# A change to a kernel

A Trainium2 kernel in Tile for eight cores. Each change is traced through the code before it is run; then its result is given, and at the end why.

## The inputs

From the reference program:

~~~python
kernel_name = 'mk_prb_d1_jaxref_r8_00089e'
~~~

The reference program's inputs, by name, type and shape, before any split over the cores:

~~~text
L0_attn_hidden_states: bfloat16 [4, 1024, 256]
L0_attn_W_in: bfloat16 [256, 4640]
L0_attn_b_in: bfloat16 [4640]
L0_attn_conv_w: bfloat16 [2560, 4]
L0_attn_conv_b: bfloat16 [2560]
L0_attn_A_log: bfloat16 [32]
L0_attn_D_param: bfloat16 [32]
L0_attn_dt_bias: bfloat16 [32]
L0_attn_norm_w: bfloat16 [2048]
L0_attn_W_out: bfloat16 [2048, 256]
L0_attn_b_out: bfloat16 [256]
L0_attn_mup_vector: bfloat16 [4640]
L0_ffn_W_router: bfloat16 [8, 256]
L0_ffn_W_sgate: bfloat16 [1, 256]
L0_ffn_Ws_gate_up: bfloat16 [256, 1408]
L0_ffn_Ws_down: bfloat16 [704, 256]
L0_ffn_We_gate_up: bfloat16 [8, 256, 352]
L0_ffn_We_down: bfloat16 [8, 176, 256]
~~~

## The kernel

This version passes the check below. Parts that the changes do not touch are left out, as marked.

~~~python
import ml_dtypes
import numpy as np
from concourse import bass, mybir
from concourse.libnrt import (
    PhysicalAddress,
    get_dma_mask_from_physical,
    logical_to_physical_core_id,
)
ACT = mybir.ActivationFunctionType
OP = mybir.AluOpType
BF = mybir.dt.bfloat16
F32 = mybir.dt.float32
AX = mybir.AxisListType
NT = 4
T = 512
NJ = 20
NH = 32
NF = 17
BIG = 30000.0
LN88 = 4.4773368
K_SEG = 117
def input_shard_spec():
    return {"L0_attn_hidden_states": (("core_a", "core_b"), None, None)}
def _consts():
    p = np.arange(128)
    ident = np.eye(128, dtype=np.float32)
    same = (p[:, None] // 64) == (p[None, :] // 64)
    upto = (same & (p[:, None] <= p[None, :])).astype(np.float32)
    after = (same & (p[:, None] > p[None, :])).astype(np.float32)
    ind = [np.repeat((p // 64 == c).astype(np.float32)[:, None], 128, 1) for c in (0, 1)]
    mean = np.zeros((128, 8, 8), np.float32)
    rows = np.zeros((128, 8, 128), np.float32)
    for gi in range(8):
        mean[:, gi, gi] = 1.0 / 256
        rows[gi, gi, :] = 1.0
    mean, rows = mean.reshape(128, 64), rows.reshape(128, 1024)
    ones = np.ones((128, 128), np.float32)
    id32 = (p[:, None] % 32 == np.arange(32)[None, :]).astype(np.float32)
    eye64 = (p[:, None] % 64 == np.arange(64)[None, :]).astype(np.float32)
# ... lines 40 to 42 left out
    for sp in range(3):
        for c in range(2):
            vc[:, 111 + sp * 2 + c] = (p // 64) == c
    small = np.concatenate([ident, upto, after, ind[0], ind[1], ones, id32, eye64, vc, mean, rows], 1)
    r = np.zeros((128, 1024), np.float32)
    col = np.arange(1024)
    for sp in range(3):
        for h in range(16):
            r[sp * 16 + h] = (col // 64) == h
# ... lines 52 to 54 left out
def _peer(arm, rank):
    base = arm.logical - arm.logical % 8
    pa = PhysicalAddress.from_phys(
        logical_to_physical_core_id(base + rank, arm.node_id_4), node_id=arm.node_id_4
    )
    return pa, get_dma_mask_from_physical(arm.pa.phys, pa.phys)
def kernel(tc, ins, outs):
    nc = tc.nc
    ins = {k: t[tuple(slice(None) for _ in t.shape)] for k, t in ins.items()}
    out = outs[0][:, :, :]
    x_in = ins["L0_attn_hidden_states"]
    w_in = ins["L0_attn_W_in"]
# ... lines 67 to 73 left out
    def open_pool(**kw):
        cm = kw.pop("kind")(**kw)
        pool = cm.__enter__()
# ... lines 77 to 79 left out
    wk = open_pool(kind=tc.sbuf_pool, name="wk", bufs=2)
# ... lines 81 to 83 left out
    dr = open_pool(kind=tc.tile_pool, name="dr", bufs=1, space=bass.MemoryType.DRAM)
    def S(shape, dt, name, tag=None):
        return sb.tile(shape, dt, name=name, tag=tag or name)
    def PB(name, dt=F32, shape=(128, 512)):
        return mmp.tile(list(shape), dt, name=name, tag="mm")
    def BIGP(name):
        return big.tile([128, 4, 512], F32, name=name, tag="big")
# ... lines 91 to 93 left out
    x_sb = S([128, NT, 256], BF, "x_sb")
    nc.sync.dma_start(
        out=x_sb[:], in_=x_in[0, bass.ds(half * T, T), :].rearrange("(i p) d -> p i d", p=128)
    )
    xh = S([3, 256], BF, "xh")
    nc.scalar.dma_start(out=xh[:], in_=x_in[0, 509:512, :])
    par = S([128, 1], F32, "par")
    nc.sync.dma_start(out=par[:], in_=par_dram[bass.ds(half, 1), :].rearrange("a p -> p a"))
    cst = S([128, small_np.shape[1]], BF, "cst")
    nc.scalar.dma_start(out=cst[:], in_=small_dram[:, :])
    ident = cst[:, 0:128]
    upto = cst[:, 128:256]
    after = cst[:, 256:384]
    ind = [cst[:, 384:512], cst[:, 512:640]]
    ones = cst[:, 640:768]
    id32 = cst[:, 768:800]
    eye64 = cst[:, 800:864]
    vconst = cst[:, 864:992]
# ... lines 112 to 118 stand in the diff
    nc.scalar.dma_start(out=vr[0:36, :], in_=ins["L0_attn_b_in"][0:4608].rearrange("(j p) -> j p", p=128))
    nc.scalar.dma_start(out=vr[36:72, :], in_=ins["L0_attn_mup_vector"][0:4608].rearrange("(j p) -> j p", p=128))
    nc.scalar.dma_start(out=vr[72:88, :], in_=ins["L0_attn_norm_w"].rearrange("(j p) -> j p", p=128))
    cw = S([NJ, 512], BF, "cw")
    nc.scalar.dma_start(out=cw[:], in_=ins["L0_attn_conv_w"].rearrange("(j p) k -> j (p k)", p=128))
    cb = S([128, NJ, 32], BF, "cb")
    cbv = ins["L0_attn_conv_b"].rearrange("(j r q) -> r j q", r=4, q=32)
    for r in range(4):
        nc.scalar.dma_start(out=cb[32 * r : 32 * r + 1, :, :], in_=cbv[r : r + 1, :, :])
    for q in range(4):
        nc.sync.dma_start(
            out=winx[:, :, q * 512 : q * 512 + 512], in_=wv[:, :, 2048 + q * 512 : 2560 + q * 512]
        )
    hv = S([128, 5, 32], BF, "hv")
    for n, ap in enumerate(
        (
            ins["L0_attn_b_in"][4608:4640],
            ins["L0_attn_mup_vector"][4608:4640],
            ins["L0_attn_dt_bias"],
            ins["L0_attn_A_log"],
            ins["L0_attn_D_param"],
        )
    ):
        nc.scalar.dma_start(out=hv[:, n, :], in_=ap.partition_broadcast(128))
    wr = S([9, 256], BF, "wr")
    nc.scalar.dma_start(out=wr[0:8, :], in_=ins["L0_ffn_W_router"][:, :])
    nc.scalar.dma_start(out=wr[8:9, :], in_=ins["L0_ffn_W_sgate"][:, :])
    bo = S([128, 256], BF, "bo")
    nc.scalar.dma_start(out=bo[:], in_=ins["L0_attn_b_out"].partition_broadcast(128))
    wgu = S([128, 2, 2, 2112], BF, "wgu", "B")
    wg, wu = wgu[:, 0], wgu[:, 1]
    we = ins["L0_ffn_We_gate_up"]
    wsv = ins["L0_ffn_Ws_gate_up"]
    for k in range(2):
        ks = slice(k * 128, (k + 1) * 128)
        for dst, c0, s0 in ((wg, 0, 0), (wu, 176, 704)):
            nc.sync.dma_start(
                out=dst[:, k, 0:1408].rearrange("p (e c) -> p e c", e=8),
                in_=we[:, ks, c0 : c0 + 176].rearrange("e p c -> p e c"),
            )
            nc.sync.dma_start(out=dst[:, k, 1408:2112], in_=wsv[ks, s0 : s0 + 704])
    wd = S([128, NF, 256], BF, "wd")
    nc.sync.dma_start(
        out=wd[:, 0:11, :], in_=ins["L0_ffn_We_down"].flatten_outer_dims().rearrange("(j p) d -> p j d", p=128)
    )
    nc.sync.dma_start(
        out=wd[:, 11:16, :], in_=ins["L0_ffn_Ws_down"][0:640, :].rearrange("(j p) d -> p j d", p=128)
    )
    nc.sync.dma_start(out=wd[0:64, 16, :], in_=ins["L0_ffn_Ws_down"][640:704, :])
    for q in range(2):
        nc.sync.dma_start(out=winz[:, :, q * 1024 : (q + 1) * 1024], in_=wv[:, :, q * 1024 : (q + 1) * 1024])
    rrs = [S([128, 2, 1024], BF, "rr%d" % n) for n in range(2)]
# ... lines 171 to 216 stand in the diff
        pe.transpose(tw[:, k, :], cwk[:, k, :], ident[0:NJ, 0:NJ])
    wconv = S([128, NJ, 4], F32, "wconv")
    v.tensor_tensor(
        wconv[:].rearrange("p j k -> p k j"), tw[:], mup[:, 16:36].unsqueeze(1).broadcast_to([128, 4, NJ]), OP.mult
# ... lines 221 to 238 stand in the diff
            pe.matmul(
                dps[:, i, :],
                xnT[:, k, i * 128 : (i + 1) * 128],
                winx[:, k, 2560:2592],
# ... lines 243 to 275 stand in the diff
            pe.matmul(
                sums[:, m, :],
                mat,
                las[:, n].rearrange("p i h -> p (i h)"),
                start=(n == 0),
                stop=(n == 2),
# ... lines 282 to 340 stand in the diff
        for src in (xnT, xnTl):
            for k in range(2):
                pe.matmul(
                    rps[:, i, :],
                    src[:, k, i * 128 : (i + 1) * 128],
                    wrT[:, k, 0:9],
# ... lines 347 to 356 left out
    v.tensor_tensor(ex[:, :, 0:8], lg[:, :, 0:8], mx[:, :, 0:1].broadcast_to([128, NT, 8]), OP.subtract)
    v.tensor_scalar(ex[:, :, 8:9], lg[:, :, 8:9], -1.0, 80.0, OP.mult, OP.min)
    a.activation(ex[:], ex[:], ACT.Exp)
    sm = S([128, NT, 2], F32, "sm")
    v.tensor_reduce(sm[:, :, 0:1], ex[:, :, 0:8], AX.X, OP.add)
    v.tensor_scalar(sm[:, :, 1:2], ex[:, :, 8:9], 1.0, None, OP.add)
    v.reciprocal(sm[:], sm[:])
    cwt = S([128, NT, 10], BF, "cwt")
    msk = S([128, NT, 8], F32, "msk")
    v.tensor_tensor(msk[:], lg[:, :, 0:8], mx[:, :, 1:2].broadcast_to([128, NT, 8]), OP.is_ge)
# ... lines 367 to 372 stand in the diff
    cwT = S([9, NT, 128], BF, "cwT")
    v.tensor_copy(cwT[:], cwp[:])
    scr2 = dr.tile([9, T], BF, name="scr2")
    nc.sync.dma_start(out=scr2[:], in_=cwT[:].rearrange("e i t -> e (i t)"))
    def gate_rows(j):
        t = cbp_pool.tile([128, T], BF, name="cbc", tag="cbc")
        q = j * 128
        end = min(q + 128, 2112)
        while q < end:
            e = min(q // 176, 8)
            nxt = end if e == 8 else min(end, (e + 1) * 176)
            nc.sync.dma_start(
                out=t[q - j * 128 : nxt - j * 128, :], in_=scr2[e, :].partition_broadcast(nxt - q)
# ... lines 386 to 478 stand in the diff
            x_tok[:, i, 16:18, :].rearrange("p j (g s) -> p (j g) s", g=4).unsqueeze(2).broadcast_to([128, 8, 4, 32]),
            wdec[:, i].rearrange("p (g r) -> p g r", r=4).unsqueeze(3).broadcast_to([128, 8, 4, 32]),
            OP.mult,
        )
        sp = [PB("sp0"), PB("sp1")]
        for gi in range(8):
            for r in range(4):
                h = gi * 4 + r
                for c in range(2):
                    pe.matmul(
                        sp[c][32 * r : 32 * r + 32, gi * 64 : gi * 64 + 64],
                        bw[64 * c : 64 * c + 64, gi, r, :],
                        x_tok[64 * c : 64 * c + 64, i, h // 2, (h % 2) * 64 : (h % 2) * 64 + 64],
# ... lines 492 to 499 stand in the diff
            t0 = i * 128 + c * 64
            for gh in range(2):
                for r in range(4):
                    rs = slice(32 * r, 32 * r + 32)
                    col = (i * 2 + gh) * 64
                    pe.matmul(
                        cbp[64 * c : 64 * c + 64, r, col : col + 64],
                        bc_ch[rs, gh, t0 : t0 + 64],
                        bc_ch[rs, 2 + gh, t0 : t0 + 64],
                        start=True,
                        stop=True,
                    )
    cbm = S([128, NT, 2, 4, 64], BF, "cbm")
    for i in range(NT):
        v.tensor_copy(
# ... lines 515 to 563 stand in the diff
            pe.matmul(
# ... lines 565 to 689 stand in the diff
~~~

## The check

Each version is built for the chip and then run in the instruction-level simulator with its race detector on. The run must end, and the outputs must be finite and agree with the reference within bounds. A version can fail by a data race, a semaphore race, a deadlock, NaN or inf, wrong values, a read of memory that it has not written, or a refusal by the build. The simulator fills memory that was never written with NaN and refuses most reads of bytes that still belong to an earlier tile. Tile gives a tile its slot at its first write; tiles of one tag take their slots in the order in which the code first writes them, while other ready work may be reordered; a deadlock over slots is found when the kernel is built.

## Change 1, to the kernel above

~~~diff
--- before.py
+++ after.py
@@ -112,7 +112,7 @@
     mean = cst[:, 992:1056].rearrange("p (a b) -> p a b", a=8)
     rows = cst[0:8, 1056:2080].rearrange("p (a b) -> p a b", a=8)
     winx = S([128, 2, 2592], BF, "winx", "D")
-    winz = S([128, 2, 2048], BF, "winz")
+    winz = S([128, 2, 2048], BF, "winz", "Z")
     wv = w_in.rearrange("(k p) c -> p k c", p=128)
     nc.sync.dma_start(out=winx[:, :, 2048:2592], in_=wv[:, :, 4096:4640])
     vr = S([88, 128], BF, "vr")
@@ -171,46 +171,41 @@
     for n in range(2):
         for hf in range(2):
             nc.sync.dma_start(out=rrs[n][:, hf, :], in_=r_dram[:, :])
-    mhalf = S([128, 128], F32, "mhalf")
-    g.memset(mhalf[:], -0.5)
-    def norm_rows(dst_hi, dst_lo, src, np_, nm):
-        st = wk.tile([np_, 6], F32, name="st" + nm, tag="st" + nm)
-        mv = wk.tile([np_, 2], F32, name="mv" + nm, tag="mv" + nm)
-        xn = wk.tile([np_, 256], F32, name="xn" + nm, tag="xn" + nm)
-        v.bn_stats(st[:], src)
-        v.bn_aggr(mv[:], st[:])
-        v.tensor_scalar(mv[:, 1:2], mv[:, 1:2], 1e-5, None, OP.add)
-        g.tensor_tensor(mv[:, 1:2], mv[:, 1:2], mhalf[0:np_, 0:1], OP.pow)
-        v.tensor_scalar(xn[:], src, mv[:, 0:1], mv[:, 1:2], OP.subtract, OP.mult)
-        v.tensor_copy(dst_hi, xn[:])
-        if dst_lo is not None:
-            v.tensor_sub(dst_lo, xn[:], dst_hi)
+    mv = S([128, 5, 2], F32, "mv")
+    g.memset(mv[:], 1.0)
+    eps = S([128, 1], F32, "eps")
+    g.memset(eps[:], 1e-5)
+    rstd = S([128, 5], F32, "rstd")
+    xnh = S([3, 256], BF, "xnh")
     xn_b = wk.tile([128, 2, NT, 256], BF, name="xn_b", tag="gt")
     xn_hi, xn_lo = xn_b[:, 0], xn_b[:, 1]
     xnT = S([128, 2, T], BF, "xnT")
     xnTl = wk.tile([128, 2, T], BF, name="xnTl", tag="rb")
-    xnh = S([3, 256], BF, "xnh")
     xnTh = S([128, 2, 4], BF, "xnTh")
-    for i in range(NT):
-        norm_rows(xn_hi[:, i, :], xn_lo[:, i, :], x_sb[:, i, :], 128, "a")
-    norm_rows(xnh[:], None, xh[:], 3, "h")
-    tp = PB("tp_hi", BF, (128, 2, T))
-    for k in range(2):
-        for i in range(NT):
-            pe.transpose(tp[:, k, i * 128 : (i + 1) * 128], xn_hi[:, i, k * 128 : (k + 1) * 128], ident)
-    v.tensor_copy(xnT[:], tp[:])
-    tph = PB("tp_h", BF, (128, 2, 4))
-    for k in range(2):
-        pe.transpose(tph[:, k, 0:3], xnh[:, k * 128 : (k + 1) * 128], ident[0:3, 0:3])
-    v.tensor_copy(xnTh[:, :, 0:3], tph[:, :, 0:3])
+    srcs = [x_sb[:, i, :] for i in range(NT)] + [xh[:]]
+    for i, src in enumerate(srcs):
+        n = src.shape[0]
+        st = wk.tile([n, 6], F32, name="bst", tag="bst%d" % n)
+        v.bn_stats(st[:], src)
+        v.bn_aggr(mv[0:n, i, :], st[:])
+    a.activation(rstd[:], mv[:, :, 1], ACT.Sqrt, bias=eps[:, 0:1])
+    v.reciprocal(rstd[:], rstd[:])
+    for i in range(NT):
+        v.tensor_scalar(xn_hi[:, i, :], x_sb[:, i, :], mv[:, i, 0:1], rstd[:, i : i + 1], OP.subtract, OP.mult)
+    v.tensor_scalar(xnh[:], xh[:], mv[0:3, 4, 0:1], rstd[0:3, 4:5], OP.subtract, OP.mult)
+    xf = wk.tile([128, NT, 256], F32, name="xf", tag="sq")
+    for i in range(NT):
+        g.tensor_scalar(xf[:, i, :], x_sb[:, i, :], mv[:, i, 0:1], rstd[:, i : i + 1], OP.subtract, OP.mult)
+    g.tensor_tensor(xn_lo, xf[:], xn_hi, OP.subtract)
+    order_eng = {mybir.EngineType.PE, mybir.EngineType.Activation}
+    man = tc.manual_schedule(engines=order_eng)
+    man.__enter__()
     vecs = S([128, 88], F32, "vecs")
     tv = PB("tv", BF, (128, 88))
     pe.transpose(tv[:], vr[:], ident[0:88, 0:88])
     v.tensor_copy(vecs[:], tv[:])
-    b_c = lambda j: vecs[:, j : j + 1]
     mup = vecs[:, 36:72]
-    bz = S([128, 16], F32, "bz")
-    v.tensor_mul(bz[:], vecs[:, 0:16], mup[:, 0:16])
+    bx = vecs[:, 16:36]
     tw = PB("tw", BF, (128, 4, NJ))
     cwk = cw[:].rearrange("j (p k) -> j k p", k=4)
     for k in range(4):
@@ -221,18 +216,42 @@
     )
     diag = S([128, NJ * 4, 32], BF, "diag", "C")
     wcf = wconv[:].rearrange("p j k -> p (j k)")
-    for c0 in (0, 40):
-        v.tensor_tensor(
-            diag[:, c0 : c0 + 40, :],
-            id32.unsqueeze(1).broadcast_to([128, 40, 32]),
-            wcf[:, c0 : c0 + 40].unsqueeze(2).broadcast_to([128, 40, 32]),
+    for eng, c0, c1 in ((v, 64, 80), (g, 0, 32), (g, 32, 64)):
+        eng.tensor_tensor(
+            diag[:, c0:c1, :],
+            id32.unsqueeze(1).broadcast_to([128, c1 - c0, 32]),
+            wcf[:, c0:c1].unsqueeze(2).broadcast_to([128, c1 - c0, 32]),
             OP.mult,
         )
+    tp = PB("tp_hi", BF, (128, 2, T))
+    for i in range(NT):
+        for k in range(2):
+            pe.transpose(tp[:, k, i * 128 : (i + 1) * 128], xn_hi[:, i, k * 128 : (k + 1) * 128], ident)
+    v.tensor_copy(xnT[:, 0, :], tp[:, 0, :])
+    a.copy(xnT[:, 1, :], tp[:, 1, :])
+    tph = PB("tp_h", BF, (128, 2, 4))
+    for k in range(2):
+        pe.transpose(tph[:, k, 0:3], xnh[:, k * 128 : (k + 1) * 128], ident[0:3, 0:3])
+    v.tensor_copy(xnTh[:, :, 0:3], tph[:, :, 0:3])
     twr = PB("twr", BF, (128, 2, 10))
     for k in range(2):
         pe.transpose(twr[:, k, 0:9], wr[:, k * 128 : (k + 1) * 128], ident[0:9, 0:9])
     wrT = S([128, 2, 10], BF, "wrT")
     v.tensor_copy(wrT[:, :, 0:9], twr[:, :, 0:9])
+    bz = S([128, 16], F32, "bz")
+    v.tensor_mul(bz[:], vecs[:, 0:16], mup[:, 0:16])
+    xp = S([128, NJ, 516], BF, "xp", "A")
+    x_tok = S([128, NT, NJ, 128], BF, "x_tok")
+    def in_proj(j, on_act):
+        ps = PB("inx")
+        for k in range(2):
+            pe.matmul(ps[:], winx[:, k, j * 128 : (j + 1) * 128], xnT[:, k, :], start=(k == 0), stop=(k == 1))
+        if on_act:
+            a.activation(xp[:, j, 4:516], ps[:], ACT.Identity, bias=bx[:, j : j + 1])
+        else:
+            v.tensor_scalar(xp[:, j, 4:516], ps[:], bx[:, j : j + 1], None, OP.add)
+    for j in (16, 17, 18, 19):
+        in_proj(j, j % 2)
     dps = PB("dps", F32, (128, NT, 32))
     for i in range(NT):
         for k in range(2):
@@ -243,33 +262,52 @@
                 start=(k == 0),
                 stop=(k == 1),
             )
-    hb = S([128, 2, 32], F32, "hb")
-    v.tensor_tensor(hb[:, 0, :], hv[:, 0, :], hv[:, 1, :], OP.mult)
-    v.tensor_tensor(hb[:, 0, :], hb[:, 0, :], hv[:, 2, :], OP.add)
+    hb = S([128, 32], F32, "hb")
+    v.tensor_tensor(hb[:], hv[:, 0, :], hv[:, 1, :], OP.mult)
+    v.tensor_tensor(hb[:], hb[:], hv[:, 2, :], OP.add)
     dt = S([128, NT, 32], F32, "dt")
     bch = lambda ap: ap.unsqueeze(1).broadcast_to([128, NT, 32])
     v.tensor_tensor(dt[:], dps[:], bch(hv[:, 1, :]), OP.mult)
-    v.tensor_tensor(dt[:], dt[:], bch(hb[:, 0, :]), OP.add)
+    v.tensor_tensor(dt[:], dt[:], bch(hb[:]), OP.add)
     a.activation(dt[:], dt[:], ACT.Softplus)
     lnd = S([128, NT, 32], F32, "lnd")
     v.tensor_scalar(lnd[:], dt[:], 1e-37, None, OP.max)
+    in_proj(0, 0)
+    in_proj(1, 1)
     a.activation(lnd[:], lnd[:], ACT.Ln)
     la = S([128, NT, 32], F32, "la")
     v.tensor_tensor(la[:], lnd[:], bch(hv[:, 3, :]), OP.add)
     v.tensor_scalar(la[:], la[:], LN88, None, OP.min)
+    in_proj(2, 0)
+    in_proj(3, 1)
     a.activation(la[:], la[:], ACT.Exp)
     v.tensor_scalar(la[:], la[:], -1.0, None, OP.mult)
-    def split3(src, dsts, nm):
+    def split3(src, dsts, nm, shape):
         rem = src
         for n, d in enumerate(dsts):
             v.tensor_copy(d, rem)
             if n < 2:
                 nr = wk.tile([128, 128], F32, name="rem" + nm, tag="rem")
-                nrv = nr[:].rearrange("p (i h) -> p i h", i=NT)
+                nrv = nr[:].rearrange("p (i h) -> p i h", i=shape)
                 v.tensor_sub(nrv, rem, d)
                 rem = nrv
     las = S([128, 3, NT, 32], BF, "las")
-    split3(la[:], [las[:, n] for n in range(3)], "a")
+    split3(la[:], [las[:, n] for n in range(3)], "a", NT)
+    for j in range(4, 16):
+        in_proj(j, j % 2)
+    halo = PB("halo", F32, (128, NJ, 4))
+    for j in range(NJ):
+        for k in range(2):
+            pe.matmul(
+                halo[:, j, 0:3],
+                winx[:, k, j * 128 : (j + 1) * 128],
+                xnTh[:, k, 0:3],
+                start=(k == 0),
+                stop=(k == 1),
+            )
+    hal = S([128, NJ, 3], F32, "hal")
+    v.tensor_tensor(hal[:], halo[:, :, 0:3], bx.unsqueeze(2).broadcast_to([128, NJ, 3]), OP.add)
+    v.tensor_scalar(xp[:, :, 1:4], hal[:], par[:, 0:1], None, OP.mult)
     sums = PB("sums", F32, (128, 4, 128))
     for m, mat in enumerate((upto, after, ind[0], ind[1])):
         for n in range(3):
@@ -282,59 +320,11 @@
             )
     esum = S([128, 4, NT, 32], F32, "esum")
     a.activation(esum[:].rearrange("p m i h -> p m (i h)"), sums[:], ACT.Exp)
-    cum = S([128, NT, 32], F32, "cum")
-    v.tensor_copy(cum[:].rearrange("p i h -> p (i h)"), sums[:, 0, :])
-    wdec = S([128, NT, 32], BF, "wdec")
-    v.tensor_tensor(wdec[:], esum[:, 1], dt[:], OP.mult)
-    dec = S([128, 2, NT, 8], F32, "dec")
-    for r in range(4):
-        v.tensor_copy(
-            dec[32 * r : 32 * r + 32],
-            esum[32 * r : 32 * r + 32, 2:4].rearrange("p c i (g r) -> p c i g r", r=4)[:, :, :, :, r],
-        )
-    vt = S([128, NT, 32], F32, "vt")
-    v.tensor_sub(vt[:], lnd[:], cum[:])
-    vpad = wk.tile([128, NT, 2, 128], BF, name="vpad", tag="rb")
-    v.tensor_copy(
-        vpad[:].rearrange("p i f c -> p (i f) c"), vconst.unsqueeze(1).broadcast_to([128, 2 * NT, 128])
-    )
-    rem = vt[:].rearrange("p i (f h) -> p (i f) h", f=2)
-    vpv = vpad[:].rearrange("p i f c -> p (i f) c")
-    for n in range(3):
-        d = vpv[:, :, n * 16 : (n + 1) * 16]
-        v.tensor_copy(d, rem)
-        if n < 2:
-            nr = wk.tile([128, 128], F32, name="remv", tag="rem")
-            nrv = nr[:].rearrange("p (i h) -> p i h", i=8)
-            v.tensor_sub(nrv, rem, d)
-            rem = nrv
-    cs = S([128, NT, 3, 32], BF, "cs")
-    split3(cum[:], [cs[:, :, n, :] for n in range(3)], "c")
-    lps = PB("lps", BF, (128, 8, 128))
-    for u in range(8):
-        pe.transpose(lps[:, u, :], vpv[:, u, :], ident)
-    lt = S([128, 8, 128], BF, "lt")
-    v.tensor_copy(lt[:], lps[:])
-    cps = PB("cps", BF, (96, NT, 128))
-    for i in range(NT):
-        pe.transpose(cps[:, i, :], cs[:, i].rearrange("p n h -> p (n h)"), ident)
-    cumT = S([96, NT, 128], BF, "cumT")
-    v.tensor_copy(cumT[:], cps[:])
-    scr = dr.tile([3, 32, NT, 2, 64], BF, name="scr")
-    nc.sync.dma_start(out=scr[:].rearrange("n h i c t -> (n h) i (c t)"), in_=cumT[:])
-    def seg_rows(i):
-        for n in range(3):
-            nc.sync.dma_start(
-                out=rrs[i % 2][111 + 2 * n : 113 + 2 * n].rearrange("c f (h t) -> c (f h) t", t=64),
-                in_=scr[n, :, i].rearrange("h c t -> c h t"),
-            )
-    seg_rows(0)
-    seg_rows(1)
     tpl = PB("tp_lo", BF, (128, 2, T))
     for k in range(2):
         for i in range(NT):
             pe.transpose(tpl[:, k, i * 128 : (i + 1) * 128], xn_lo[:, i, k * 128 : (k + 1) * 128], ident)
-    a.copy(xnTl[:], tpl[:])
+    v.tensor_copy(xnTl[:], tpl[:])
     rps = PB("rps", F32, (128, NT, 9))
     for i in range(NT):
         n = 0
@@ -367,6 +357,73 @@
     v.tensor_mul(msk[:], msk[:], ex[:, :, 0:8])
     v.tensor_tensor(cwt[:, :, 0:8], msk[:], sm[:, :, 0:1].broadcast_to([128, NT, 8]), OP.mult)
     v.tensor_copy(cwt[:, :, 8:9], sm[:, :, 1:2])
+    wdec = S([128, NT, 32], BF, "wdec")
+    v.tensor_tensor(wdec[:], esum[:, 1], dt[:], OP.mult)
+    dec = S([128, 8, 8], F32, "dec")
+    for r in range(4):
+        v.tensor_copy(
+            dec[32 * r : 32 * r + 32].rearrange("p (i c) g -> p c i g", c=2),
+            esum[32 * r : 32 * r + 32, 2:4].rearrange("p c i (g r) -> p c i g r", r=4)[:, :, :, :, r],
+        )
+    pfin = S([128, 8, 8], F32, "pfin")
+    g.memset(pfin[:, 7, :], 1.0)
+    for n in range(6, -1, -1):
+        g.tensor_tensor(pfin[:, n, :], pfin[:, n + 1, :], dec[:, n + 1, :], OP.mult)
+    diagp = wk.tile([128, 8, 8, 32], BF, name="diagp", tag="sq")
+    g.tensor_tensor(
+        diagp[:].rearrange("p n g q -> p (n g) q"),
+        id32.unsqueeze(1).broadcast_to([128, 64, 32]),
+        pfin[:].rearrange("p n g -> p (n g)").unsqueeze(2).broadcast_to([128, 64, 32]),
+        OP.mult,
+    )
+    cvb = BIGP("cvb")
+    conv_no = [0]
+    def conv_group(i, js):
+        w = len(js) * 32
+        c0 = (conv_no[0] % 2) * 256
+        conv_no[0] += 1
+        for r in range(4):
+            pe.matmul(
+                cvb[:, r, c0 : c0 + w],
+                ones[32 * r : 32 * r + 1, :],
+                cb[32 * r : 32 * r + 1, js[0] : js[0] + len(js), :],
+                start=True,
+                stop=False,
+                skip_group_check=True,
+            )
+        for n, j in enumerate(js):
+            for k in range(4):
+                for r in range(4):
+                    rs = slice(32 * r, 32 * r + 32)
+                    pe.matmul(
+                        cvb[:, r, c0 + n * 32 : c0 + n * 32 + 32],
+                        xp[rs, j, 1 + k + i * 128 : 129 + k + i * 128],
+                        diag[rs, j * 4 + k, :],
+                        start=False,
+                        stop=(k == 3),
+                        skip_group_check=True,
+                    )
+        a.activation(
+            x_tok[:, i, js[0] : js[0] + len(js), :].rearrange("p j (r q) -> p j r q", r=4),
+            cvb[:, :, c0 : c0 + w].rearrange("p r (j q) -> p j r q", q=32),
+            ACT.Silu,
+        )
+    for i in range(NT):
+        conv_group(i, [16, 17, 18, 19])
+    cum = S([128, NT, 32], F32, "cum")
+    v.tensor_copy(cum[:].rearrange("p i h -> p (i h)"), sums[:, 0, :])
+    vt = S([128, NT, 32], F32, "vt")
+    v.tensor_sub(vt[:], lnd[:], cum[:])
+    vpad = wk.tile([128, NT, 2, 128], BF, name="vpad", tag="rb")
+    v.tensor_copy(
+        vpad[:].rearrange("p i f c -> p (i f) c"), vconst.unsqueeze(1).broadcast_to([128, 2 * NT, 128])
+    )
+    vpv = vpad[:].rearrange("p i f c -> p (i f) c")
+    split3(
+        vt[:].rearrange("p i (f h) -> p (i f) h", f=2), [vpv[:, :, n * 16 : (n + 1) * 16] for n in range(3)], "v", 8
+    )
+    cs = S([128, NT, 3, 32], BF, "cs")
+    split3(cum[:], [cs[:, :, n, :] for n in range(3)], "c", NT)
     cwp = PB("cwp", BF, (9, NT, 128))
     for i in range(NT):
         pe.transpose(cwp[:, i, :], cwt[:, i, 0:9], ident)
@@ -386,93 +443,44 @@
             )
             q = nxt
         return t
-    xp = S([128, NJ, 516], BF, "xp", "A")
-    x_tok = S([128, NT, NJ, 128], BF, "x_tok")
-    order = [16, 17, 18, 19] + list(range(16))
-    halo = PB("halo", F32, (128, NJ, 4))
-    for n, j in enumerate(order):
-        c0 = j * 128
-        for k in range(2):
-            pe.matmul(halo[:, j, 0:3], winx[:, k, c0 : c0 + 128], xnTh[:, k, 0:3], start=(k == 0), stop=(k == 1))
-    bx = vecs[:, 16:36]
-    hal = S([128, NJ, 3], F32, "hal")
-    v.tensor_tensor(hal[:], halo[:, :, 0:3], bx.unsqueeze(2).broadcast_to([128, NJ, 3]), OP.add)
-    v.tensor_scalar(xp[:, :, 1:4], hal[:], par[:, 0:1], None, OP.mult)
-    def conv_group(js):
-        for i in range(NT):
-            cv = BIGP("cv")
-            w = len(js) * 32
-            assert js == list(range(js[0], js[0] + len(js)))
-            for r in range(4):
-                pe.matmul(
-                    cv[:, r, 0:w],
-                    ones[32 * r : 32 * r + 1, :],
-                    cb[32 * r : 32 * r + 1, js[0] : js[0] + len(js), :],
-                    start=True,
-                    stop=False,
-                    skip_group_check=True,
-                )
-            for n, j in enumerate(js):
-                for k in range(4):
-                    for r in range(4):
-                        rs = slice(32 * r, 32 * r + 32)
-                        pe.matmul(
-                            cv[:, r, n * 32 : n * 32 + 32],
-                            xp[rs, j, 1 + k + i * 128 : 129 + k + i * 128],
-                            diag[rs, j * 4 + k, :],
-                            start=False,
-                            stop=(k == 3),
-                            skip_group_check=True,
-                        )
-            a.activation(
-                x_tok[:, i, js[0] : js[0] + len(js), :].rearrange("p j (r q) -> p j r q", r=4),
-                cv[:, :, 0:w].rearrange("p r (j q) -> p j r q", q=32),
-                ACT.Silu,
-            )
-    for n, j in enumerate(order):
-        c0 = j * 128
-        ps = PB("inx")
-        for k in range(2):
-            pe.matmul(ps[:], winx[:, k, c0 : c0 + 128], xnT[:, k, :], start=(k == 0), stop=(k == 1))
-        if n % 2 == 0:
-            v.tensor_scalar(xp[:, j, 4:516], ps[:], bx[:, j : j + 1], None, OP.add)
-        else:
-            a.activation(xp[:, j, 4:516], ps[:], ACT.Identity, bias=bx[:, j : j + 1])
-        if n == 3:
-            conv_group([16, 17, 18, 19])
-        elif n == 11:
-            conv_group(list(range(0, 8)))
-    conv_group(list(range(8, 16)))
-    wo = S([128, 16, 256], BF, "wo", "D")
-    nc.sync.dma_start(out=wo[:], in_=ins["L0_attn_W_out"].rearrange("(j p) d -> p j d", p=128))
-    for j in range(16):
-        g.tensor_scalar(wo[:, j, :], wo[:, j, :], vecs[:, 72 + j : 73 + j], None, OP.mult)
-    dskip = S([128, NH, 64], BF, "dskip", "C")
-    g.tensor_tensor(
-        dskip[:],
-        eye64.unsqueeze(1).broadcast_to([128, NH, 64]),
-        hv[:, 4, :].unsqueeze(2).broadcast_to([128, NH, 64]),
-        OP.mult,
-    )
-    bc_ch = wk.tile([128, 4, T], BF, name="bc_ch", tag="mt")
-    ce = S([128, NT, 8, 128], BF, "ce")
+    lps = PB("lps", BF, (128, 8, 128))
+    for u in range(8):
+        pe.transpose(lps[:, u, :], vpv[:, u, :], ident)
+    lt = S([128, 8, 128], BF, "lt")
+    v.tensor_copy(lt[:], lps[:])
+    cps = PB("cps", BF, (96, NT, 128))
+    for i in range(NT):
+        pe.transpose(cps[:, i, :], cs[:, i].rearrange("p n h -> p (n h)"), ident)
+    cumT = S([96, NT, 128], BF, "cumT")
+    v.tensor_copy(cumT[:], cps[:])
+    scr = dr.tile([3, 32, NT, 2, 64], BF, name="scr")
+    nc.scalar.dma_start(out=scr[:].rearrange("n h i c t -> (n h) i (c t)"), in_=cumT[:])
+    def seg_rows(i):
+        for n in range(3):
+            nc.scalar.dma_start(
+                out=rrs[i % 2][111 + 2 * n : 113 + 2 * n].rearrange("c f (h t) -> c (f h) t", t=64),
+                in_=scr[n, :, i].rearrange("h c t -> c h t"),
+            )
+    seg_rows(0)
+    seg_rows(1)
+    hid = S([128, NF, T], BF, "hid")
+    gate = {}
+    def ffn_up(j):
+        m = min(128, 2112 - j * 128)
+        ga = PB("ga")
+        ua = PB("ua")
+        for dst, w in ((ga, wg), (ua, wu)):
+            for k in range(2):
+                pe.matmul(dst[0:m, :], w[:, k, j * 128 : j * 128 + m], xnT[:, k, :], start=(k == 0), stop=(k == 1))
+        cbc = gate[j] = gate_rows(j) if j <= 11 else gate[11]
+        sg = wk.tile([128, 512], BF, name="sg", tag="sg")
+        a.activation(sg[0:m, :], ga[0:m, :], ACT.Silu)
+        v.tensor_mul(sg[0:m, :], sg[0:m, :], cbc[0:m, :])
+        v.tensor_mul(hid[0:m, j, :], ua[0:m, :], sg[0:m, :])
+    bc_ch = wk.tile([128, 4, T], BF, name="bc_ch", tag="gt")
+    ce = S([128, NT, 8, 128], BF, "ce", "D")
     sloc = S([128, 2 * NT, 512], BF, "sloc")
-    for i in range(NT):
-        bp = PB("bp", BF, (128, 4, 128))
-        for n in range(4):
-            pe.transpose(bp[:, n, :], x_tok[:, i, 16 + n, :], ident)
-        v.tensor_copy(bc_ch[:, :, i * 128 : (i + 1) * 128], bp[:])
-        ct = wk.tile([128, 8, 4, 32], BF, name="ct", tag="rb")
-        v.tensor_tensor(
-            ct[:],
-            x_tok[:, i, 18:20, :].rearrange("p j (g s) -> p (j g) s", g=4).unsqueeze(2).broadcast_to([128, 8, 4, 32]),
-            esum[:, 0, i].rearrange("p (g r) -> p g r", r=4).unsqueeze(3).broadcast_to([128, 8, 4, 32]),
-            OP.mult,
-        )
-        cp = PB("cp", BF, (128, 8, 128))
-        for gi in range(8):
-            pe.transpose(cp[:, gi, :], ct[:, gi].rearrange("p r s -> p (r s)"), ident)
-        a.copy(ce[:, i], cp[:])
+    def chunk_states(i):
         bw = wk.tile([128, 8, 4, 32], BF, name="bw", tag="bw")
         v.tensor_tensor(
             bw[:],
@@ -492,8 +500,98 @@
                         start=True,
                         stop=True,
                     )
-        for c in range(2):
-            a.copy(sloc[:, 2 * i + c, :], sp[c][:])
+        v.tensor_copy(sloc[:, 2 * i, :], sp[0][:])
+        a.copy(sloc[:, 2 * i + 1, :], sp[1][:])
+    def c_rows(i):
+        bp = PB("bp", BF, (128, 4, 128))
+        for n in range(4):
+            pe.transpose(bp[:, n, :], x_tok[:, i, 16 + n, :], ident)
+        v.tensor_copy(bc_ch[:, :, i * 128 : (i + 1) * 128], bp[:])
+        ct = wk.tile([128, 8, 4, 32], BF, name="ct", tag="rb")
+        g.tensor_tensor(
+            ct[:],
+            x_tok[:, i, 18:20, :].rearrange("p j (g s) -> p (j g) s", g=4).unsqueeze(2).broadcast_to([128, 8, 4, 32]),
+            esum[:, 0, i].rearrange("p (g r) -> p g r", r=4).unsqueeze(3).broadcast_to([128, 8, 4, 32]),
+            OP.mult,
+        )
+        return ct
+    def c_scaled(i, ct):
+        cp = PB("cp", BF, (128, 8, 128))
+        for gi in range(8):
+            pe.transpose(cp[:, gi, :], ct[:, gi].rearrange("p r s -> p (r s)"), ident)
+        v.tensor_copy(ce[:, i], cp[:])
+    cts = {}
+    for i in range(NT):
+        conv_group(i, list(range(0, 8)))
+        conv_group(i, list(range(8, 16)))
+        if i:
+            chunk_states(i - 1)
+        cts[i] = c_rows(i)
+        ffn_up(2 * i)
+        if i:
+            c_scaled(i - 1, cts[i - 1])
+        ffn_up(2 * i + 1)
+    chunk_states(3)
+    ffn_up(8)
+    c_scaled(3, cts[3])
+    sfp = PB("sfp")
+    for n in range(8):
+        for gi in range(8):
+            for r in range(4):
+                rs = slice(32 * r, 32 * r + 32)
+                pe.matmul(
+                    sfp[rs, gi * 64 : gi * 64 + 64],
+                    diagp[rs, n, gi, :],
+                    sloc[rs, n, gi * 64 : gi * 64 + 64],
+                    start=(n == 0 and gi == 0),
+                    stop=(n == 7),
+                    skip_group_check=True,
+                )
+    sfin = S([128, 512], BF, "sfin")
+    a.copy(sfin[:], sfp[:])
+    st0 = S([128, 512], BF, "st0")
+    g.memset(st0[:], 0.0)
+    sts = [st0] + [S([128, 512], BF, "st%d" % n) for n in range(1, 8)]
+    groups = [list(range(8))]
+    with tc.collective(replica_groups=groups, shared_outs=[st0[:]], sems=1) as cc:
+        for arm in tc.SwitchCoreId([mybir.EngineType.Pool], n=128):
+            rank = arm.logical % 8
+            pa, mask = _peer(arm, rank ^ 1)
+            if rank % 2 == 0:
+                cc.remote_dma(
+                    st0[:], sfin[:], remote_sem=cc.sems[0], pid=pa.pnc, routing_id=pa.rid, dma_engine_mask=mask
+                )
+            else:
+                cc.wait_entry_barrier(synchronizes=[st0[:]])
+                cc.wait_inc(cc.sems[0], bin(mask).count("1"), acquire=[st0[:]])
+    for n in range(7):
+        tmp = wk.tile([128, 512], F32, name="rtmp", tag="rtmp")
+        g.tensor_tensor(
+            tmp[:].rearrange("p (g q) -> p g q", q=64),
+            sts[n][:].rearrange("p (g q) -> p g q", q=64),
+            dec[:, n, :].unsqueeze(2).broadcast_to([128, 8, 64]),
+            OP.mult,
+        )
+        g.tensor_tensor(sts[n + 1][:], tmp[:], sloc[:, n, :], OP.add)
+    for j in range(9, NF):
+        ffn_up(j)
+    sz = S([128, 16, T], BF, "sz", "B")
+    for j in range(16):
+        zp = PB("zp")
+        for k in range(2):
+            pe.matmul(zp[:], winz[:, k, j * 128 : (j + 1) * 128], xnT[:, k, :], start=(k == 0), stop=(k == 1))
+        a.activation(sz[:, j, :], zp[:], ACT.Silu, bias=bz[:, j : j + 1], scale=mup[:, j : j + 1])
+    wo = S([128, 16, 256], BF, "wo", "Z")
+    nc.sync.dma_start(out=wo[:], in_=ins["L0_attn_W_out"].rearrange("(j p) d -> p j d", p=128))
+    for j in range(16):
+        v.tensor_scalar(wo[:, j, :], wo[:, j, :], vecs[:, 72 + j : 73 + j], None, OP.mult)
+    dskip = S([128, NH, 64], BF, "dskip", "C")
+    g.tensor_tensor(
+        dskip[:],
+        eye64.unsqueeze(1).broadcast_to([128, NH, 64]),
+        hv[:, 4, :].unsqueeze(2).broadcast_to([128, NH, 64]),
+        OP.mult,
+    )
     cbp = BIGP("cbp")
     for i in range(NT):
         for c in range(2):
@@ -515,49 +613,32 @@
             cbm[:, i],
             cbp[:, :, i * 128 : (i + 1) * 128].rearrange("p r (f t) -> p f r t", f=2),
         )
-    st0 = S([128, 512], BF, "st0")
-    g.memset(st0[:], 0.0)
-    sts = [st0] + [S([128, 512], BF, "st%d" % n) for n in range(1, 9)]
-    groups = [list(range(8))]
-    with tc.collective(replica_groups=groups, shared_outs=[st0[:]], sems=1) as cc:
-        for arm in tc.SwitchCoreId([mybir.EngineType.Pool], n=128):
-            rank = arm.logical % 8
-            if rank % 2 == 1:
-                _, mask = _peer(arm, rank ^ 1)
-                cc.wait_entry_barrier(synchronizes=[st0[:]])
-                cc.wait_inc(cc.sems[0], bin(mask).count("1"), acquire=[st0[:]])
-        for n in range(8):
-            tmp = wk.tile([128, 512], F32, name="rtmp", tag="rtmp")
-            g.tensor_tensor(
-                tmp[:].rearrange("p (g q) -> p g q", q=64),
-                sts[n][:].rearrange("p (g q) -> p g q", q=64),
-                dec[:, n % 2, n // 2, :].unsqueeze(2).broadcast_to([128, 8, 64]),
-                OP.mult,
-            )
-            g.tensor_tensor(sts[n + 1][:], tmp[:], sloc[:, n, :], OP.add)
-        for arm in tc.SwitchCoreId([mybir.EngineType.Pool], n=128):
-            rank = arm.logical % 8
-            if rank % 2 == 0:
-                pa, mask = _peer(arm, rank ^ 1)
-                cc.remote_dma(
-                    st0[:], sts[8][:], remote_sem=cc.sems[0], pid=pa.pnc, routing_id=pa.rid, dma_engine_mask=mask
-                )
-    hid = S([128, NF, T], BF, "hid", "A")
-    for j in range(NF):
-        m = min(128, 2112 - j * 128)
-        ga = PB("ga")
-        ua = PB("ua")
-        for dst, w in ((ga, wg), (ua, wu)):
-            for k in range(2):
-                pe.matmul(dst[0:m, :], w[:, k, j * 128 : j * 128 + m], xnT[:, k, :], start=(k == 0), stop=(k == 1))
-        cbc = gate_rows(j) if j <= 11 else cbc
-        sg = wk.tile([128, 512], BF, name="sg", tag="sg")
-        a.activation(sg[0:m, :], ga[0:m, :], ACT.Silu)
-        v.tensor_mul(sg[0:m, :], sg[0:m, :], cbc[0:m, :])
-        v.tensor_mul(hid[0:m, j, :], ua[0:m, :], sg[0:m, :])
     acc = S([128, NT, 256], F32, "acc")
     g.tensor_tensor(acc[:], x_sb[:], bo[:].unsqueeze(1).broadcast_to([128, NT, 256]), OP.add)
-    for i in range(NT):
+    mall = S([128, NT, NH, 64], BF, "mall", "A")
+    mts = [mall[:, i] for i in range(NT)]
+    def within(i):
+        for qd in range(4):
+            sgp = PB("sgp")
+            pe.matmul(
+                sgp[:],
+                lt[0:K_SEG, i * 2 + qd // 2, :],
+                rrs[i % 2][0:K_SEG, qd // 2, (qd % 2) * 512 : (qd % 2) * 512 + 512],
+                start=True,
+                stop=True,
+            )
+            ee = wk.tile([128, 512], BF, name="ee", tag="ee")
+            a.activation(ee[:], sgp[:], ACT.Exp)
+            v.tensor_tensor(
+                mts[i][:, qd * 8 : qd * 8 + 8, :].rearrange("p (g r) t -> p g r t", r=4),
+                ee[:].rearrange("p (g r t) -> p g r t", g=2, r=4),
+                cbm[:, i, qd // 2, (qd % 2) * 2 : (qd % 2) * 2 + 2, :].unsqueeze(2).broadcast_to([128, 2, 4, 64]),
+                OP.mult,
+            )
+        v.tensor_add(mts[i], mts[i], dskip[:])
+        if i + 2 < NT:
+            seg_rows(i + 2)
+    def ffn_down(i):
         fp = PB("fp", F32, (128, 256))
         for j in range(NF):
             m = min(128, 2112 - j * 128)
@@ -565,125 +646,128 @@
                 fp[:], hid[0:m, j, i * 128 : (i + 1) * 128], wd[0:m, j, :], start=(j == 0), stop=(j == NF - 1)
             )
         v.tensor_tensor(acc[:, i, :], fp[:], acc[:, i, :], OP.add)
-    sz = S([128, 16, T], BF, "sz", "B")
-    for j in range(16):
-        zp = PB("zp")
-        for k in range(2):
-            pe.matmul(zp[:], winz[:, k, j * 128 : (j + 1) * 128], xnT[:, k, :], start=(k == 0), stop=(k == 1))
-        a.activation(sz[:, j, :], zp[:], ACT.Silu, bias=bz[:, j : j + 1], scale=mup[:, j : j + 1])
-    gat = S([128, 8, NT, 256], BF, "gat", "A")
+    gat = dr.tile([8, NT, 128, 256], BF, name="gat")
+    zero = S([128, 256], BF, "zero")
+    g.memset(zero[:], 0.0)
+    nc.sync.dma_start(
+        out=gat[:].rearrange("r i p d -> p (r i) d"), in_=zero[:].unsqueeze(1).broadcast_to([128, 32, 256])
+    )
     osb = S([128, NT, 256], BF, "osb")
-    g.memset(gat[:].rearrange("p r i d -> p (r i d)").bitcast(F32), 0.0)
-    with tc.collective(replica_groups=groups, shared_outs=[gat[:]], sems=NT, stream="gather") as cc:
-        for i in range(NT):
-            mt = wk.tile([128, NH, 64], BF, name="mt", tag="mt")
-            for qd in range(4):
-                sgp = PB("sgp")
+    def scan_out(i):
+        mt = mts[i]
+        yp = BIGP("yp")
+        ypv = yp[:].rearrange("p (c f) n -> p c f n", c=2)
+        for h in range(NH):
+            gi, r = h // 4, h % 4
+            ct_, hh = r // 2, h % 2
+            for c in range(2):
+                cs_ = slice(64 * c, 64 * c + 64)
                 pe.matmul(
-                    sgp[:],
-                    lt[0:K_SEG, i * 2 + qd // 2, :],
-                    rrs[i % 2][0:K_SEG, qd // 2, (qd % 2) * 512 : (qd % 2) * 512 + 512],
-                    start=True,
-                    stop=True,
+                    ypv[64 * hh : 64 * hh + 64, c, ct_, gi * 64 : gi * 64 + 64],
+                    x_tok[cs_, i, h // 2, hh * 64 : hh * 64 + 64],
+                    mt[cs_, h, :],
+                    start=(gi == 0),
+                    stop=False,
+                    skip_group_check=True,
                 )
-                ee = wk.tile([128, 512], BF, name="ee", tag="ee")
-                a.activation(ee[:], sgp[:], ACT.Exp)
+        for gi in range(8):
+            for c in range(2):
+                for r in range(4):
+                    ct_, hh = r // 2, r % 2
+                    rs = slice(32 * r, 32 * r + 32)
+                    pe.matmul(
+                        ypv[64 * hh : 64 * hh + 64, c, ct_, gi * 64 : gi * 64 + 64],
+                        sts[2 * i + c][rs, gi * 64 : gi * 64 + 64],
+                        ce[rs, i, gi, c * 64 : c * 64 + 64],
+                        start=False,
+                        stop=True,
+                        skip_group_check=True,
+                    )
+        gt = wk.tile([128, 16, 128], BF, name="gt", tag="gt")
+        gtv = gt[:].rearrange("p (g f) t -> p f g t", f=2)
+        szv = sz[:].rearrange("p (g f) t -> p f g t", f=2)
+        for c in range(2):
+            for f in range(2):
                 v.tensor_tensor(
-                    mt[:, qd * 8 : qd * 8 + 8, :].rearrange("p (g r) t -> p g r t", r=4),
-                    ee[:].rearrange("p (g r t) -> p g r t", g=2, r=4),
-                    cbm[:, i, qd // 2, (qd % 2) * 2 : (qd % 2) * 2 + 2, :].unsqueeze(2).broadcast_to([128, 2, 4, 64]),
+                    gtv[:, f, :, c * 64 : c * 64 + 64],
+                    ypv[:, c, f, :].rearrange("p (g t) -> p g t", t=64),
+                    szv[:, f, :, i * 128 + c * 64 : i * 128 + c * 64 + 64],
                     OP.mult,
                 )
-            if i + 2 < NT:
-                seg_rows(i + 2)
-            yp = BIGP("yp")
-            ypv = yp[:].rearrange("p (c f) n -> p c f n", c=2)
-            for h in range(NH):
-                gi, r = h // 4, h % 4
-                ct_, hh = r // 2, h % 2
-                for c in range(2):
-                    dst = ypv[64 * hh : 64 * hh + 64, c, ct_, gi * 64 : gi * 64 + 64]
-                    cs_ = slice(64 * c, 64 * c + 64)
-                    xw = x_tok[cs_, i, h // 2, hh * 64 : hh * 64 + 64]
-                    pe.matmul(dst, xw, dskip[cs_, h, :], start=(gi == 0), stop=False, skip_group_check=True)
-                for c in range(2):
-                    dst = ypv[64 * hh : 64 * hh + 64, c, ct_, gi * 64 : gi * 64 + 64]
-                    cs_ = slice(64 * c, 64 * c + 64)
-                    xw = x_tok[cs_, i, h // 2, hh * 64 : hh * 64 + 64]
-                    pe.matmul(dst, xw, mt[cs_, h, :], start=False, stop=False, skip_group_check=True)
-            for gi in range(8):
-                for c in range(2):
-                    for r in range(4):
-                        ct_, hh = r // 2, r % 2
-                        rs = slice(32 * r, 32 * r + 32)
-                        pe.matmul(
-                            ypv[64 * hh : 64 * hh + 64, c, ct_, gi * 64 : gi * 64 + 64],
-                            sts[2 * i + c][rs, gi * 64 : gi * 64 + 64],
-                            ce[rs, i, gi, c * 64 : c * 64 + 64],
-                            start=False,
-                            stop=True,
-                            skip_group_check=True,
-                        )
-            gt = wk.tile([128, 16, 128], BF, name="gt", tag="gt")
-            gtv = gt[:].rearrange("p (g f) t -> p f g t", f=2)
-            szv = sz[:].rearrange("p (g f) t -> p f g t", f=2)
-            for c in range(2):
-                for f in range(2):
-                    v.tensor_tensor(
-                        gtv[:, f, :, c * 64 : c * 64 + 64],
-                        ypv[:, c, f, :].rearrange("p (g t) -> p g t", t=64),
-                        szv[:, f, :, i * 128 + c * 64 : i * 128 + c * 64 + 64],
-                        OP.mult,
-                    )
-            sq = wk.tile([128, 16, 128], BF, name="sq", tag="sq")
-            v.tensor_mul(sq[:], gt[:], gt[:])
-            vp = PB("vp", F32, (8, 128))
-            for j in range(16):
-                pe.matmul(vp[:], mean[:, j // 2, :], sq[:, j, :], start=(j == 0), stop=(j == 15))
-            vs = wk.tile([8, 128], F32, name="vs", tag="vs")
-            v.tensor_scalar(vs[:], vp[:], 1e-5, None, OP.add)
-            rs8 = wk.tile([8, 128], BF, name="rs8", tag="rs8")
-            g.tensor_tensor(rs8[:], vs[:], mhalf[0:8, :], OP.pow)
-            rb = wk.tile([128, 8, 128], BF, name="rb", tag="rb")
-            for q in range(2):
-                rbp = PB("rbp", F32, (128, 4, 128))
-                for n in range(4):
-                    pe.matmul(rbp[:, n, :], rows[:, 4 * q + n, :], rs8[:], start=True, stop=True)
-                a.copy(rb[:, 4 * q : 4 * q + 4, :], rbp[:])
-            yn = wk.tile([128, 16, 128], BF, name="yn", tag="sq")
-            v.tensor_tensor(
-                yn[:].rearrange("p (g f) t -> p g f t", f=2),
-                gt[:].rearrange("p (g f) t -> p g f t", f=2),
-                rb[:].unsqueeze(2).broadcast_to([128, 8, 2, 128]),
-                OP.mult,
-            )
-            op = PB("op", F32, (128, 256))
-            for j in range(16):
-                pe.matmul(op[:], yn[:, j, :], wo[:, j, :], start=(j == 0), stop=(j == 15))
-            v.tensor_tensor(osb[:, i, :], op[:], acc[:, i, :], OP.add)
-            for arm in tc.SwitchCoreId([mybir.EngineType.Pool], n=128):
-                rank = arm.logical % 8
-                if rank != 0:
-                    pa, mask = _peer(arm, 0)
-                    cc.remote_dma(
-                        gat[:, rank, i, :],
-                        osb[:, i, :],
-                        remote_sem=cc.sems[i],
-                        pid=pa.pnc,
-                        routing_id=pa.rid,
-                        dma_engine_mask=mask,
-                    )
-                else:
-                    total = 0
-                    for src in range(1, 8):
-                        base = arm.logical - rank
-                        spa = logical_to_physical_core_id(base + src, arm.node_id_4)
-                        total += bin(get_dma_mask_from_physical(spa, arm.pa.phys)).count("1")
-                    if i == 0:
-                        cc.wait_entry_barrier(synchronizes=[gat[:]])
-                    cc.wait_inc(cc.sems[i], total, acquire=[gat[:, :, i, :]])
-            ov = out.rearrange("b s d -> (b s) d").rearrange("(r i p) d -> i p r d", r=8, p=128)
-            nc.sync.dma_start(out=ov[i][:, 1:8, :], in_=gat[:, 1:8, i, :])
-            nc.sync.dma_start(out=ov[i][:, 0, :], in_=osb[:, i, :])
+        sq = wk.tile([128, 16, 128], BF, name="sq", tag="sq")
+        a.activation(sq[:], gt[:], ACT.Square)
+        return gt, sq
+    def norm_out(i, gt, sq):
+        vp = PB("vp", F32, (8, 128))
+        for j in range(16):
+            pe.matmul(vp[:], mean[:, j // 2, :], sq[:, j, :], start=(j == 0), stop=(j == 15))
+        s8 = wk.tile([8, 128], F32, name="s8", tag="s8")
+        a.activation(s8[:], vp[:], ACT.Sqrt, bias=eps[0:8, 0:1])
+        rs8 = wk.tile([8, 128], BF, name="rs8", tag="rs8")
+        with nc.allow_low_precision("the factor multiplies bf16 operands"):
+            v.reciprocal(rs8[:], s8[:])
+        rb = wk.tile([128, 8, 128], BF, name="rb", tag="rb")
+        for q in range(2):
+            rbp = PB("rbp", F32, (128, 4, 128))
+            for n in range(4):
+                pe.matmul(rbp[:, n, :], rows[:, 4 * q + n, :], rs8[:], start=True, stop=True)
+            a.copy(rb[:, 4 * q : 4 * q + 4, :], rbp[:])
+        yn = wk.tile([128, 16, 128], BF, name="yn", tag="sq")
+        v.tensor_tensor(
+            yn[:].rearrange("p (g f) t -> p g f t", f=2),
+            gt[:].rearrange("p (g f) t -> p g f t", f=2),
+            rb[:].unsqueeze(2).broadcast_to([128, 8, 2, 128]),
+            OP.mult,
+        )
+        return yn
+    ov = out.rearrange("b s d -> (b s) d").rearrange("(r i p) d -> i p r d", r=8, p=128)
+    def project(cc, i, yn):
+        op = PB("op", F32, (128, 256))
+        for j in range(16):
+            pe.matmul(op[:], yn[:, j, :], wo[:, j, :], start=(j == 0), stop=(j == 15))
+        v.tensor_tensor(osb[:, i, :], op[:], acc[:, i, :], OP.add)
+        for arm in tc.SwitchCoreId([mybir.EngineType.Pool], n=128):
+            rank = arm.logical % 8
+            if rank != 0:
+                pa, mask = _peer(arm, 0)
+                cc.remote_dma(
+                    gat[rank, i],
+                    osb[:, i, :],
+                    remote_sem=cc.sems[i],
+                    pid=pa.pnc,
+                    routing_id=pa.rid,
+                    dma_engine_mask=mask,
+                )
+            else:
+                total = 0
+                for src in range(1, 8):
+                    base = arm.logical - rank
+                    spa = logical_to_physical_core_id(base + src, arm.node_id_4)
+                    total += bin(get_dma_mask_from_physical(spa, arm.pa.phys)).count("1")
+                if i == 0:
+                    cc.wait_entry_barrier(synchronizes=[gat[:]])
+                cc.wait_inc(cc.sems[i], total, acquire=[gat[:, i]])
+        nc.sync.dma_start(out=ov[i][:, 1:8, :], in_=gat[1:8, i].rearrange("r p d -> p r d"))
+        nc.sync.dma_start(out=ov[i][:, 0, :], in_=osb[:, i, :])
+    with tc.collective(replica_groups=groups, shared_outs=[gat[:]], sems=NT, stream="gather") as cc:
+        within(0)
+        ffn_down(0)
+        within(1)
+        ffn_down(1)
+        y = {}
+        y[0] = scan_out(0)
+        within(2)
+        ffn_down(2)
+        within(3)
+        ffn_down(3)
+        yn = norm_out(0, *y[0])
+        y[1] = scan_out(1)
+        project(cc, 0, yn)
+        for i in range(1, NT):
+            yn = norm_out(i, *y[i])
+            if i + 1 < NT:
+                y[i + 1] = scan_out(i + 1)
+            project(cc, i, yn)
+    man.__exit__(None, None, None)
     for cm in reversed(pools):
         cm.__exit__(None, None, None)
~~~

### Trace

1. The diff in order.
 - `winz` gets tag "Z", later shared by `wo`.
 - The norm becomes batched: `mv` [128,5,2], `eps`, `rstd` [128,5], `xf` in wk tag "sq", with Sqrt and reciprocal in place of a Pool pow.
 - `manual_schedule` fixes the order of PE and Activation.
 - `diag` is split over v and g. `in_proj` is interleaved. `split3` gets a shape argument.
 - `dec` becomes [128,8,8]; `pfin` and `diagp` are new.
 - One long-lived `cvb` with halves 0/256 replaces one `cv` per group.
 - `hid` gets its own tag, `ce` moves to "D", `bc_ch` to "gt", `mall` to "A".
 - `sfp`/`sfin` feed the first collective; the state loop moves after it.
 - `dskip` is added into `mts`. `gat` becomes a DRAM tile. The tail is split into stages.

2. Norm. Does Sqrt read unwritten rows? `xh` fills only `mv[0:3, 4, :]`, but `g.memset(mv[:], 1.0)` covers rows 3 to 127, so sqrt(1+1e-5) is finite. `rstd` is then 1/sqrt(var+1e-5), the old pow(-0.5). `xf` is written by g from SBUF operands with fp32 [P,1] scalars, which is legal on Pool. `xn_lo` is `xf - xn_hi`, the same residue as before.

3. Name order. `bx` is set right after `vecs`, before `in_proj`. `xnT` is written in two halves (v and a) before `in_proj(16)`. The two readers of `tp` share one 2 KiB bank, and Tile serialises two engines on a bank of one tensor. `halo` follows `xnTh`; conv reads `xp` columns 1 to 515, covered by 1:4 and 4:516. `bz` precedes `sz`.

4. `split3` with shape 8: `nr` 128 columns become [8,16], matching `vpv[:, :, n*16:(n+1)*16]`. With NT they become [4,32].

5. `cvb`. Trip 0 uses columns 0..127, trip 1 256..383; trip 4 (eight j) uses 0..255, trip 5 256..511. The last column is 511, so each r stays in its bank. Does the `start=True` of trip 1 spoil trip 0? It clears bits over the bank, not data, and trip 0's matmuls all precede it in PE order, where matmuls complete in program order. Does ACT read columns 0:128 while PE writes 256 on in the same bank? That pair would collide on the chip. Disjoint columns do not help, but Tile tracks same-bank pairs of different engines within a tensor, and this is one tensor. It costs overlap, not order. Row tile r writes only bank r.

6. Slots, wk bufs=2.
 - "gt": `xn_b`, `bc_ch`, gt0, gt1, and so on. gt0 needs `xn_b`, last read by `tpl`; gt1 needs `bc_ch`, last read by `cbp`; gt2 needs gt0, last read in `norm_out(0)`, before `scan_out(2)`.
 - "sq": `xf`, `diagp`, sq0, yn0, sq1. sq0 takes `xf`'s slot, yn0 takes `diagp`'s after `sfp`, sq1 waits for `vp` of tile 0, issued earlier.
 - "rb": `xnTl`, `vpad`, ct0, ct1. ct2 waits for `c_scaled(0)`, called at i=1, before `c_rows(2)` at i=2.
 - "big": `cvb`, `cbp`, yp0..3, each fully read before the next is written.
 - "mm": `sums` lives past `tpl` and `rps` to the `cum` copy. That is three at once, and two live `sp` tiles are already needed elsewhere. The pool's bufs line is left out.
 - "D": `ce` follows the last `winx` read. "B": `sz` follows `ffn_up(16)`. "Z": `wo` follows the `zp` loop. "A": `mall` follows the last conv. "C": `dskip` follows the last `diag` read.
 Every old tile's last accessor precedes the new tile's first write in the code, so the fixed PE and ACT orders add no cycle.

7. Space. `hid` adds 17408 bytes. `ce` saves 8192, wk "mt" saves 2×4096, and the old xna/xnh tags save about 3 KiB. `st8` is replaced by `sfin`. Growth is about zero; "A" stays at `xp`'s 20640 bytes.

8. Final state. `dec` index is 2i+c: the destination `(i c) g -> p c i g` matches source `p c i g`. `pfin[7]=1`, `pfin[6]=dec[7]`, down to `pfin[0]`, the product of dec[1..7]. `diagp[rs, n, gi]` is pfin times a 32×32 identity, so `sfp` sums pfin[n]·sloc[n]. That equals the old `sts[8]` where `st0` is zero, which holds on even ranks, the only senders.
 Flags: `start` at n=0, gi=0 for each r clears quadrant r of one bank; gi=1..7 then overwrite, and n≥1 adds. Four row tiles write one bank here: is that a PE collision? Each r owns its own quadrant, and the measured collision needs the same bank and quadrant. Vendor text is stricter, forbidding different row tiles in a bank. The retained `ypv` state matmuls also put r=0 and r=1 in one bank in different quadrants.

9. First collective. Even ranks send `sfin` without a `wait_inc`; odd ranks call `wait_entry_barrier` and `wait_inc` with the mask's popcount. No wait circle forms. The odd core's loop reads `st0` through `acquire=[st0[:]]`. `st0` is memset before `shared_outs`. `sts` reaches st7, and 2i+c is at most 7.

10. `dskip` in `mts`. `eye64`·D on the diagonal added to M gives the same product as two matmuls, with one bf16 rounding. `start=(gi == 0)` still comes first in each bank and quadrant pair. `ffn_up` j=12..16 reuse `gate[11]`, whose rows are all expert row 8 (1408 on).

11. `norm_out`. Sqrt reads `vp` in PSUM with bias `eps[0:8, 0:1]`; the bf16 reciprocal stands inside `allow_low_precision`. `rs8` is [8,128], matching `rows`.

12. `gat` in DRAM. It is zeroed as [128,32,256] from `zero`, so slots read on cores other than 0 are written. Rank r sends [128,256] to `gat[rank, i]`; rank 0 waits on `cc.sems[i]` for the sum of the popcounts, then the output DMA reads `gat[1:8, i]` behind `acquire=[gat[:, i]]`. Is HBM a legal remote destination? The Trainium skill speaks of remote DMAs into HBM when it describes transpose hangs, and there is no transposing DMA here. How the builder resolves a peer's DRAM tile is not printed.

13. WAR on `rrs`: `seg_rows(2)` follows the `sgp` reads in `within(0)`; its DMA on the scalar queue waits for matmuls already issued. `scr` is written before.

14. Weighing. No printed line yields a certain fault. The riskiest new accesses are the DRAM `gat` target, closed by `wait_inc(..., acquire=[gat[:, i]])` and the zero DMA under `shared_outs`, and the half-bank reuse of `cvb`, closed by bank-level tracking inside one tile. A pass is expected; the remaining doubt is a builder refusal or race on the remote DRAM write.

Verdict before the run: it passes the check (chance of passing: 75 in 100).

### Result

The version passed the check.

## Why change 1 passed

A near version produced NaN or inf:

~~~text
concourse.bass_interp.WorkerFailure: Worker process crashed during simulation: 7 (exit code 1)
Worker 7 raised bass_rust.NonfiniteError: gat_3084 has 229376 nan elements, 100%
~~~

From that version to this one:

~~~diff
--- before.py
+++ after.py
@@ -648,4 +648,9 @@
         v.tensor_tensor(acc[:, i, :], fp[:], acc[:, i, :], OP.add)
     gat = dr.tile([8, NT, 128, 256], BF, name="gat")
+    zero = S([128, 256], BF, "zero")
+    g.memset(zero[:], 0.0)
+    nc.sync.dma_start(
+        out=gat[:].rearrange("r i p d -> p (r i) d"), in_=zero[:].unsqueeze(1).broadcast_to([128, 32, 256])
+    )
     osb = S([128, NT, 256], BF, "osb")
     def scan_out(i):
~~~

The place most easily broken is the output DMA `out=ov[i][:, 1:8, :], in_=gat[1:8, i]...`, which every core issues. The gather's remote sends target only rank 0, so on ranks 1 to 7 nothing from the collective writes the local `gat`. The old kernel protected that read with `g.memset(gat[:]...bitcast(F32), 0.0)` on an SBUF tile. The change moves `gat` to a DRAM tile and keeps the protection as `zero` plus a DMA that covers all 8×4 blocks.

The near version lacks exactly those lines. Its message names worker 7 and `gat_3084` with 229376 NaN elements, 100%: 7×128×256 = 229376, the size of one `gat[1:8, i]` read. The deciding rule, that memory never written holds NaN, comes from the stated check and shows in the message.

On rank 0 the same bytes are written by the peers. `wait_inc` there only declares the count, and `acquire=[gat[:, i]]` holds the later DMA read until all seven sends have landed. Declaring `gat` in `shared_outs` likely keeps the zero fill ahead of those remote writes; no version without it is printed, so that is not run.

The trace in hindsight. The forecast was right, and step 12 decided it: `gat` is "zeroed as [128,32,256] from `zero`, so slots read on cores other than 0 are written". That is the line whose absence produced the NaN.

Step 7 is false where it says "the old xna/xnh tags save about 3 KiB". Each is 256 fp32 = 1024 bytes per partition, two tags with two buffers each, so 4096 bytes; the conclusion on space stands.

The pass settles for the build and simulator the doubts about a DRAM remote target and the slots of "mm". The first rested on builder behaviour not printed, the second on a left-out bufs line. The one-bank writes of `sfp` from four row tiles also passed the simulator, which settles nothing about the chip.

To carry over. When a gather buffer that only one core receives into is moved to another memory, check that the other cores, which run the same output read, still have a local write covering every byte read.
